# A change to a kernel

A Trainium2 kernel in raw Bass. Each change is traced through the code before it is run; then its result is given, and at the end why.

## The inputs

From the reference program:

~~~python
kernel_name = 'mk_gnn_preln_d2_gnn_r32_8db48f'
~~~

The reference program's inputs, by name, type and shape:

~~~text
x: float32 [625, 512]
src: int32 [10000]
dst: int32 [10000]
edge_type_3: int32 [10000]
node_type_3: int32 [625]
L0_gnn_W_rel: float32 [3, 512, 512]
L0_gnn_b_rel: float32 [3, 512]
L0_gnn_W_self: float32 [3, 512, 512]
L0_gnn_b_self: float32 [3, 512]
L1_gnn_W_qkv: float32 [1536, 512]
L1_gnn_b_qkv: float32 [1536]
L1_gnn_W_ff: float32 [512, 512]
L1_gnn_b_ff: float32 [512]
~~~

## The kernel

This version passes the check below. Parts that the changes do not touch are left out, as marked.

~~~python
from contextlib import ExitStack
import concourse.bass as bass
from concourse import mybir
F32 = mybir.dt.float32
F32R = mybir.dt.float32r
F16 = mybir.dt.float16
F8 = mybir.dt.float8e4
U32 = mybir.dt.uint32
I32 = mybir.dt.int32
ALU = mybir.AluOpType
ACT = mybir.ActivationFunctionType
AX = mybir.AxisListType
P = 128
BIG = 1.0e30
EPS = 1e-5
EXACT16 = 2048
def gnn_kernel(nc, x_d, src_d, dst_d, etype_d, ntype_d, wrel_d, brel_d, wself_d, bself_d,
               wqkv_d, bqkv_d, wff_d, bff_d, out_d):
    N, D = x_d.shape
    E = src_d.shape[0]
    R = wrel_d.shape[0]
    T = wself_d.shape[0]
    DK = 64
    H = D // DK
    KD = D // P
    NT = -(-N // P)
    NP = NT * P
    LAST = N - (NT - 1) * P
    EVEN = LAST // 16 * 16
    EL = 125
    EC = E // EL
    WIN = 32
    NW = NP // WIN
    G, F = 6, 1
    PIPE_FROM, PIPE_OVER = 8, 11
    HALF = NP // 2
    NK = N + N % 2
    KEY_COLS = (HALF, NK - HALF)
    SORTED = NT + T - 1
    SP = SORTED * P
    KEYS = NT * R * WIN
    SCALE = float(DK) ** -0.5
    BG = 32
    BROWS = 2 * BG + R + T
    NS, NPR = 3, 6
    assert (N, D, E, R, T) == (625, 512, 10000, 3, 3) and EC * EL == E
    with ExitStack() as ctx:
        def sb(name, shape, dt):
            return ctx.enter_context(nc.sbuf_tensor(name, shape, dt))
        def sem(name):
            return ctx.enter_context(nc.semaphore(name))
# ... lines 52 to 88 left out
        Z_BYTES = 2 * KD * NP * 4
        W_BYTES = 2 * KD * D * 4
        RAW_BYTES = KD * D * 4
        ARENA = 167936 + NP * 4
        ctx.enter_context(nc.sbuf_tensor("arena", [P, ARENA // 4], F32))
        arena0 = nc.sbuf_base - ARENA
        def place(name, offset, shape, dt):
            return nc.alloc_sbuf_tensor_at(name, shape, dt, offset=arena0 + offset)
# ... lines 97 to 99 left out
        o_r4 = o_raw + 2 * RAW_BYTES + 2048
# ... lines 101 to 105 left out
        h2T = place("h2T", o_z1, [P, 2, KD, NP], F32R)
# ... lines 107 to 127 left out
        bounds = place("bounds", o_r4 + 64000, [1, 3, 32], I32)
        bounds_f = place("bounds_f", o_r4 + 64384, [1, 4, 32], F32)
        tile_iota = place("tile_iota", o_r4 + 61280, [P, 8], F32)
        full = place("full", o_r4 + 61312, [P, NT], F32)
        above = place("above", o_r4 + 61344, [P, T, NT], F32)
        place_f = place("place_f", o_r4 + 61408, [P, NT, T], F32)
        place_n = place("place_n", o_r4 + 61472, [P, NT], F32)
        zero_rows = place("zero_rows", o_ss, [P, D], F32)
        mlog = place("mlog", o_r4 + 43136, [P, 2, 512], F32)
        self_sum = place("self_sum", o_ss, [P, NT, D], F32)
        in0 = place("in0", o_z0, [P, NT, D], F32)
        cnt6 = place("cnt6", o_ss + NT * D * 4, [BROWS, NP], F32R)
        wvT = place("wvT", o_r4, [P, 2, KD, D], F32R)
        wqkT = place("wqkT", o_r4 + 16384, [P, 2, KD, 2 * D], F32R)
        wffT = place("wffT", o_r4 + 49152, [P, 2, KD, D], F32R)
        q_st = place("q_st", o_z0, [P, H, NP], F32R)
        k_hi = place("k_hi", o_z0 + 20480, [P, H, NP], F32R)
        k_lo = place("k_lo", o_z0 + 40960, [P, H, NP], F32R)
        v_sb = place("v_sb", o_z0 + 61440, [P, NT, D], F32)
        qk_f = place("qk_f", o_ss, [P, 2, NP], F32)
        s_sb = place("s_sb", o_ss + 5120, [P, NS, NP], F32)
        p_sb = place("p_sb", o_r4, [P, NPR, NP], F32)
        pT = place("pT", o_z1, [P, NT * H, P], F32)
        msg_f = place("msg_f", o_r4 + 23040, [P, KD, P], F32)
        r_sb = place("r_sb", o_r4 + 25088, [P, KD, P], F32)
        msgT = place("msgT", o_r4 + 27136, [P, 2, 2, KD, P], F32R)
        sorted_d = nc.dram_tensor("sorted_rows", [SP, D], F32, kind="Internal").ap()
        self_d = nc.dram_tensor("self_rows", [SP, D], F32, kind="Internal").ap()
        norm_hl = place("norm_hl", o_r4 + 35328, [P, 2, H, DK], F32R)
        banks = ctx.enter_context(nc.psum_tensor("banks", [P, 8, 512], F32))
# ... lines 158 to 162 left out
        s_bias = sem("s_bias")
# ... lines 164 to 200 left out
        s_ufree = sem("s_ufree")
# ... lines 202 to 209 left out
        s_qk = sem("s_qk")
# ... lines 211 to 215 left out
        s_exp = sem("s_exp")
# ... lines 217 to 230 left out
        def z_units(r):
            return [("z", r, dt, half) for dt in range(KD) for half in range(2)]
        schedule = z_units(0) + z_units(1)
        for it in range(NT):
            schedule += [("gemm", 0, it), ("m", it, 0), ("m", it, 1)]
        schedule += [("cnt", 0, 0), ("cnt", 1, 0)] + z_units(2)
        wt_units = [("wt", g, kt) for g in range(3) for kt in range(KD)]
        for it in range(NT):
            schedule += [("gemm", 1, it)] + wt_units[3 * it:3 * it + 3]
        schedule += [("wt", 3, 0), ("wt", 3, 1)]
        for it in range(NT):
            schedule += [("gemm", 2, it), ("sum", it)]
            if it >= 2:
                schedule.append(("h2T", it - 2, 0))
            schedule.append(("ln", it))
            if it == 0:
                schedule += [("wt", 3, 2), ("wt", 3, 3)]
        schedule += [("v", 0, 0), ("v", 1, 0), ("h2T", 3, 0), ("v", 2, 0), ("h2T", 4, 0), ("v", 3, 0), ("v", 4, 0)]
        EARLY = 2 * (KD - 1)
        for a in range(KD):
            schedule.append(("k", a, 0))
            if a >= 2:
                schedule.append(("exp", 2 * a - 3))
            schedule += [("k", a, 1), ("q", a, 0)]
            if a >= 1:
                schedule += [("score", 2 * a - 2), ("smax", 2 * a - 2)]
            schedule.append(("q", a, 1))
            if a >= 1:
                schedule += [("score", 2 * a - 1), ("smax", 2 * a - 1)]
            schedule.append(("split_q", a))
            if a >= 1:
                schedule.append(("exp", 2 * a - 2))
        schedule.append(("exp", EARLY - 1))
        ATTENTION = ("score", "smax", "exp", "split_q")
        ring = [u for u in schedule if u[0] not in ("gemm", "sum", "ln") + ATTENTION]
        number = {u: n for n, u in enumerate(ring)}
        def bank(u):
            return banks[:, 5 + number[u] % 3, :]
        pipe_side = {w: [] for w in range(NW)}
        pipe_side[PIPE_FROM] += [("turn", 0), ("turn", 1)]
        for t in range(SORTED):
            pipe_side[PIPE_FROM + t * PIPE_OVER // SORTED] += [("self", t)] + [("turn", t + 2)] * (t + 2 < SORTED)
        pipe = [u for w in range(NW) for u in pipe_side[w]]
        pipe_no = {u: n for n, u in enumerate(pipe)}
        def pipe_bank(u):
            return banks[:, 2 + pipe_no[u] % 3, :]
        act_units = [u for u in ring if u[0] in ("z", "wt", "h2T", "q", "k")]
        act_done = {u: n + 1 for n, u in enumerate(act_units)}
        m_units = [u for u in ring if u[0] == "m"]
        def m_cols(part):
            return (0, 4 * P) if part == 0 else (4 * P, P)
        TURN, PV, RB, FF, FF_STEP = 3.2, 2.8, 10.8, 2.2, 0.3
        placed = []
        for n in range(EARLY, NT * H):
            placed += [(n, "score", n), (n + 0.1, "smax", n), (n + 0.7, "exp", n)]
        turn_at = [TURN + 4 * f / NT for f in range(NT * NT * H // 4)]
        for f, at in enumerate(turn_at):
            placed += [(at, "turn", f), (at + 0.1, "fill", f)]
        pv_at = [turn_at[((2 * n + 2) * NT - 1) // 4] + PV for n in range(NT * KD)]
        placed += [(pv_at[n // 2 * 2 + 1], "pv", n) for n in range(NT * KD)]
        for it in range(NT):
            msg_at = max(pv_at[(it + 1) * KD - 1], it * H + RB) + 0.1
            placed += [((it + 1) * H, "norm", it), (it * H + RB, "rb", it)]
            if it < NT - 1:
                placed += [(msg_at, "msg", it * KD + a) for a in range(KD)]
                placed += [(msg_at + FF + FF_STEP * kt, "ff", it * KD + kt) for kt in range(KD)]
                placed.append((msg_at + FF + FF_STEP * (KD - 1) + 0.1, "out", it))
            else:
                pair_at = [max(pv_at[it * KD + a // 2 * 2 + 1], it * H + RB) + 0.1 for a in range(KD)]
                placed += [(pair_at[a], "msg", it * KD + a) for a in range(KD)]
                placed += [(pair_at[-1] + FF_STEP * kt, "ff", it * KD + kt) for kt in range(KD)]
                placed.append((pair_at[-1] + FF_STEP * KD, "out", it))
        attention = [(kind, n) for _, kind, n in sorted(placed, key=lambda step: step[0])]
        KCOPY = [(a, hh) for a in range(KD) for hh in range(2)]
        def turned_weights(g, part, kt):
            if g < 2:
                return wqkT[:, part, kt, g * D:(g + 1) * D]
            return (wvT if g == 2 else wffT)[:, part, kt, :]
        def pv_place(it, a):
            return banks[:, 4, a * P:(a + 1) * P] if it < NT - 1 else banks[:, a, 0:P]
        def split_count(n):
            return 4 * ((n + 1) // 2) + 2 * (n // 2)
        WINDOW_CHUNKS, PICK, PICKED, BOUNDS, EDGE_KEYS, MASKS, BIASES = 3, 6, 7, 10, 11, 14, 16
        BIASES_IN = 9 * 16
        FILLS = 25
        RSUMS, SSUMS = NT * (R - 1), R * (NT - 1)
        b_raw = ybuf[0:BROWS, 0, :]
        block = ctx.enter_context(nc.Block())
        @block.sync
        def _(sp):
            sp.dma_start(edges_i[:, 1, :], dst_d.rearrange("(c p) -> c p", p=EL)).then_inc(s_dst, 16)
            sp.dma_start(edges_i[:, 0, :], src_d.rearrange("(c p) -> c p", p=EL)).then_inc(s_edges, 16)
            sp.wait_ge(s_fill, 2)
            sp.dma_start(xs[:, 0:NT - 1, :], x_d[0:(NT - 1) * P, :].rearrange("(t p) d -> p t d", p=P)
# ... lines 325 to 328 left out
            def self_weights(t):
                sp.dma_start(w_self[:, t * KD * D:(t + 1) * KD * D].rearrange("p (k n) -> p k n", k=KD),
                             wself_d[t].rearrange("(k p) n -> p k n", p=P)).then_inc(s_wself[t], 16)
            self_weights(0)
            sp.wait_ge(s_scat, 16 * NT)
            for half, (t0, t1) in enumerate(((0, 2), (2, SORTED))):
                sp.dma_start(hs[:, t0:t1, :], sorted_d[t0 * P:t1 * P, :].rearrange("(t p) d -> p t d", p=P)
                             ).then_inc(s_hs[half], 16)
            self_weights(1)
            self_weights(2)
            for q in range(R + 4):
# ... lines 340 to 345 left out
                elif q >= 2:
                    sp.wait_ge(s_unit, number[("wt", q - 2 - R, KD - 1)] + 1)
                if q < R:
                    w = wrel_d[q].rearrange("(k p) n -> p k n", p=P)
# ... lines 350 to 363 left out
        def _(pool):
            nc.gpsimd.memset(ntype_i[:], 0).then_inc(s_fill, 1)
            nc.gpsimd.memset(xs[:, NT - 1, :], 0.0).then_inc(s_fill, 1)
            nc.gpsimd.memset(ident[:], 0.0).then_inc(s_fill, 1)
            pool.wait_ge(s_fill, 3)
            nc.gpsimd.affine_select(out=ident[:], in_=ident[:], compare_op=ALU.not_equal, fill=1.0, base=0,
                                    pattern=[[-1, P]], channel_multiplier=1).then_inc(s_fill, 1)
# ... lines 371 to 381 left out
            nc.gpsimd.memset(edge_keys[:], 0.0).then_inc(s_fill, 1)
            pool.wait_ge(s_fill, 4)
            nc.gpsimd.tensor_copy(ident16[:], ident[:]).then_inc(s_fill, 1)
            nc.gpsimd.tensor_copy(ident_r[:], ident[:]).then_inc(s_ident, 1)
# ... lines 386 to 390 left out
            nc.gpsimd.iota(full[:], [[P, NT]], base=0, channel_multiplier=0,
                           allow_small_or_imprecise_dtypes=True).then_inc(s_fill, 1)
            pool.wait_ge(s_fill, 17)
            nc.gpsimd.memset(full[:, 0:1], -1.0).then_inc(s_fill, 1)
            nc.gpsimd.affine_select(out=below[:], in_=ones[:], compare_op=ALU.is_gt, fill=0.0, base=0,
# ... lines 396 to 398 left out
            nc.gpsimd.memset(eps_c[:], EPS).then_inc(s_fill, 1)
            pool.wait_ge(s_fill, 20)
            for r in range(R):
                nc.gpsimd.memset(sel6[:, r, r:BROWS:BG], 1.0).then_inc(s_fill, 1)
            def weights_lo(q, kt):
                pool.wait_ge(s_whi, q + 1)
                nc.gpsimd.tensor_tensor(w_hl[q % 2][:, 1, kt], raw[q % 2][:, kt],
                                        w_hl[q % 2][:, 0, kt].bitcast(F32), ALU.subtract).then_inc(s_wlo, 1)
            pool.wait_ge(s_place, 1)
            pool.wait_ge(s_zero, 16)
            for it in range(NT):
                pool.wait_ge(s_y0, it + 1)
                nc.gpsimd.indirect_dma_start(sorted_d, bass.IndirectOffsetOnAxis(ap=place_u[:, it:it + 1], axis=0),
                                             in0[:, it, :], None).then_inc(s_scat, 16)
            for it in range(NT):
                pool.wait_ge(s_h16hi, it + 1)
                nc.gpsimd.tensor_tensor(h16[:, 1, it, :], in0[:, it, :], h16[:, 0, it, :], ALU.subtract
                                        ).then_inc(s_h16lo, 1)
            for kt in range(KD):
                weights_lo(0, kt)
            pool.wait_ge(s_kept, 16 * SORTED)
            for it in range(NT):
                nc.gpsimd.indirect_dma_start(self_sum[:, it, :], None, self_d,
# ... lines 422 to 425 left out
            for n, u in enumerate(m_units):
                _, it, part = u
                c0, cn = m_cols(part)
                pool.wait_ge(s_ln, n + 1)
                pool.wait_ge(s_ufree, number[u] + 1)
                nc.gpsimd.tensor_tensor(mask_add[:, it, c0:c0 + cn], mask_add[:, it, c0:c0 + cn],
                                        mlog[:, n % 2, 0:cn], ALU.subtract).then_inc(s_mask, 1)
            for kt in range(KD):
                weights_lo(2, kt)
            for it in range(NT):
                pool.wait_ge(s_bias, BIASES_IN)
                pool.wait_ge(s_y, it + 1)
                nc.gpsimd.tensor_tensor(xs[:, it, :], xs[:, it, :], bff_rows[:], ALU.add).then_inc(s_xb, 1)
            pool.wait_ge(s_xb, NT)
            for n, (a, hh) in enumerate(KCOPY):
                pool.wait_ge(s_qk, split_count(2 * a + 1))
                if n:
                    pool.wait_ge(s_kcl, n)
                me, other = 64 * hh, 64 - 64 * hh
                nc.gpsimd.tensor_copy(k_lo[other:other + 64, 2 * a + hh, 0:NK],
                                      k_lo[me:me + 64, 2 * a + hh, 0:NK].bitcast(F32)).then_inc(s_kcl, 1)
            pool.wait_ge(s_kcl, len(KCOPY))
            for n in range(NT * KD):
                it, a = divmod(n, KD)
                pool.wait_ge(s_mhi, n + 1)
                nc.gpsimd.tensor_tensor(msgT[:, it % 2, 1, a], msg_f[:, a], msgT[:, it % 2, 0, a].bitcast(F32),
                                        ALU.subtract).then_inc(s_mlo, 1)
        @block.scalar
        def _(act):
# ... lines 455 to 465 left out
            def weights_hi(q):
                act.wait_ge(s_raw[q % 2], 16 * (q // 2 + 1))
                if q < 2:
                    act.wait_ge(s_pipe, len(pipe))
                else:
                    act.wait_ge(s_gemm, q - 1)
                nc.scalar.activation(w_hl[q % 2][:, 0], raw[q % 2][:], ACT.Copy).then_inc(s_whi, 1)
            def standard_deviation(layer, t0, t1, count):
                act.wait_ge(s_var, count)
                nc.scalar.activation(rstd[:, layer, t0:t1, 0], mv[:, layer, t0:t1, 1], ACT.Sqrt,
                                     bias=eps_c[:]).then_inc(s_std, 1)
            def store_window(w):
                act.wait_ge(s_slot, G * (w + 1))
                nc.scalar.activation(adjT[:, :, :, w * WIN:(w + 1) * WIN],
                                     banks[:, w % 2, 0:NT * R * WIN].rearrange("p (t r i) -> p t r i", t=NT, r=R),
                                     ACT.Copy).then_inc(s_adj, 1)
# ... lines 482 to 489 left out
            def rows0(it):
                nc.scalar.activation(in0[:, it, :], xs[:, it, :], ACT.Relu, bias=shift[:, 0, it:it + 1],
                                     scale=rstd[:, 0, it, 1:2]).then_inc(s_y0, 1)
            def h16_hi(it):
                act.wait_ge(s_y0, it + 1)
                nc.scalar.activation(h16[:, 0, it, :], in0[:, it, :], ACT.Copy).then_inc(s_h16hi, 1)
# ... lines 496 to 499 left out
            def unit_part(u):
                kind = u[0]
                if kind not in ("z", "wt", "h2T", "q", "k"):
                    return
                act.wait_ge(s_unit, number[u] + 1)
                if kind == "h2T":
                    it = u[1]
                    ins = nc.scalar.activation(h2T[:, 0, :, it * P:(it + 1) * P],
                                               bank(u).rearrange("p (k i) -> p k i", k=KD), ACT.Relu)
                elif kind == "z":
                    _, r, dt, half = u
                    if u == ("z", 0, 0, 0):
                        act.wait_ge(s_h16lo, NT)
                    if u == ("z", 1, 0, 0):
                        act.wait_ge(s_kept, 16 * SORTED)
                    ins = nc.scalar.activation(zT[r % 2][:, 0, dt, half * HALF:(half + 1) * HALF],
                                               bank(u)[:, 0:HALF], ACT.Copy)
                elif kind == "wt":
                    _, g, kt = u
                    if u == ("wt", 0, 0):
                        act.wait_ge(s_mask, len(m_units))
                    ins = nc.scalar.activation(turned_weights(g, 0, kt), bank(u), ACT.Copy)
                else:
                    _, a, half = u
                    n = a if kind == "k" else KD + a
                    order = 2 * a + (kind == "q")
                    cn = KEY_COLS[half] if kind == "k" else HALF
                    if order == 0:
                        act.wait_ge(s_keys, BIASES)
                    if order >= 2:
                        act.wait_ge(s_qk, split_count(order - 1))
                    ins = nc.scalar.activation(qk_f[:, order % 2, half * HALF:half * HALF + cn], bank(u)[:, 0:cn],
                                               ACT.Identity, bias=bqk[:, n:n + 1],
                                               scale=-SCALE if kind == "q" else 1.0)
                ins.then_inc(s_uhi, 1)
            def pipe_copy(u):
                kind, t = u
                act.wait_ge(s_pipe, pipe_no[u] + 1)
                if kind == "turn":
                    to = hsT[:, t % 4]
                    if t >= 4:
                        act.wait_ge(s_pipe, pipe_no[("self", t - 4)] + 1)
                    ins = nc.scalar.activation(to, pipe_bank(u).rearrange("p (k i) -> p k i", k=KD), ACT.Copy)
                else:
                    ins = nc.scalar.activation(hs[:, t, :], pipe_bank(u), ACT.Copy)
                ins.then_inc(s_pcopy, 1)
            def exponentials(n):
                it, h = divmod(n, H)
                act.wait_ge(s_smax, n + 1)
                if n >= NPR:
                    act.wait_ge(s_tr, -(-(n - NPR + 1) * NT // 4))
                nc.scalar.activation(p_sb[:, n % NPR, :], s_sb[:, n % NS, :], ACT.Exp, scale=-1.0,
                                     bias=neg_max[:, it, h:h + 1],
                                     accum_out=denom[:, it, h:h + 1]).then_inc(s_exp, 1)
# ... lines 554 to 565 left out
            for u in schedule:
                if u in (("z", 1, 0, 0), ("z", 2, 0, 0)):
                    weights_hi(u[1])
                if u[0] == "m":
                    cn = m_cols(u[2])[1]
                    act.wait_ge(s_mc, n_ln + 1)
                    if n_ln >= 2:
                        act.wait_ge(s_mask, n_ln - 1)
                    nc.scalar.activation(mlog[:, n_ln % 2, 0:cn], mcount[:, n_ln % 2, 0:cn], ACT.Ln
                                         ).then_inc(s_ln, 1)
                    n_ln += 1
                    continue
                if u[0] == "ln":
# ... lines 579 to 581 left out
                    if it >= 2:
                        act.wait_ge(s_unit, number[("h2T", it - 2, 0)] + 1)
                    nc.scalar.activation(ybuf[:, it % 2, :], xs[:, it, :], ACT.Identity, bias=shift[:, 1, it:it + 1],
                                         scale=rstd[:, 1, it, 1:2]).then_inc(s_y, 1)
                    if it == NT - 1:
                        nc.scalar.activation(warm[:, 1:2], eps_c[:], ACT.Exp)
                    continue
                if u[0] == "exp":
                    exponentials(u[1])
                if u[0] in ("gemm", "sum") + ATTENTION:
                    continue
                unit_part(u)
                if u[0] == "k" and u[2] == 1:
                    a = u[1]
                    for hh in range(2):
                        me, other = 64 * hh, 64 - 64 * hh
                        act.wait_ge(s_qk, split_count(2 * a) + hh + 1)
                        nc.scalar.activation(k_hi[other:other + 64, 2 * a + hh, 0:NK],
                                             k_hi[me:me + 64, 2 * a + hh, 0:NK].bitcast(F32), ACT.Copy
                                             ).then_inc(s_kcp, 1)
                if u[0] == "q" and u[2] == 1:
                    a = u[1]
                    act.wait_ge(s_uhi, act_done[u])
                    for hh in range(2):
                        me = 64 * hh
                        nc.scalar.activation(q_st[me:me + 64, 2 * a + hh, :], qk_f[me:me + 64, 1, :],
                                             ACT.Copy).then_inc(s_qhi, 1)
            for step in attention:
                kind, n = step
                if kind == "exp":
                    exponentials(n)
                elif kind == "fill" and n % 2 == 0:
                    act.wait_ge(s_tr, n + 1)
                    if 4 * n + 3 >= NT * H:
                        act.wait_ge(s_pv, (4 * n + 3 - NT * H) // (2 * NT) + 1)
                    nc.scalar.activation(pT[:, 4 * n % (NT * H):4 * n % (NT * H) + 4, :],
                                         banks[:, 5 + n % 2, :].rearrange("p (s i) -> p s i", s=4), ACT.Copy
                                         ).then_inc(s_pta, 1)
# ... lines 620 to 632 left out
        def _(dve):
            links = [0]
            def chain(ins):
                links[0] += 1
                ins.then_inc(s_chain, 1)
                dve.wait_ge(s_chain, links[0])
            nc.vector.memset(b_raw, 0.0).then_inc(s_b0, 1)
            dve.wait_ge(s_dst, 16)
            nc.vector.tensor_reduce(chunk_mm[:, 0:1], edges_i[:, 1, :], AX.X, ALU.min).then_inc(s_keys, 1)
            nc.vector.tensor_reduce(chunk_mm[:, 1:2], edges_i[:, 1, :], AX.X, ALU.max).then_inc(s_keys, 1)
            nc.vector.tensor_scalar(tiles_i[:, 1, :], edges_i[:, 1, :], 5, None, ALU.arith_shift_right)
            dve.wait_ge(s_edges, 32)
# ... lines 645 to 649 left out
            def statistics(layer, it):
                chain(nc.vector.bn_stats(stats[:, it, :], xs[:, it, :]))
                return nc.vector.bn_aggr(mv[:, layer, it, :], stats[:, it, :])
# ... lines 653 to 678 left out
            def window_bounds():
                dve.wait_ge(s_prep, 4)
                brow = banks[0:1, 3, 0:2 * NW]
                chain(nc.vector.tensor_copy(bounds_f[:, 0:2, 0:NW], brow.rearrange("p (b w) -> p b w", b=2)))
                chain(nc.vector.scalar_tensor_tensor(out=bounds_f[:, 2, 0:NW], in0=bounds_f[:, 0, 0:NW], scalar=1.0,
                                                     in1=bounds_f[:, 1, 0:NW], op0=ALU.add, op1=ALU.max))
                chain(nc.vector.tensor_tensor(bounds_f[:, 3, 0:NW], bounds_f[:, 2, 0:NW], bounds_f[:, 0, 0:NW],
                                              ALU.subtract))
                chain(nc.vector.tensor_reduce(bounds_f[:, 3, NW:NW + 1], bounds_f[:, 3, 0:NW], AX.X, ALU.max))
                nc.vector.tensor_copy(bounds[:, 2, 0:NW + 1], bounds_f[:, 3, 0:NW + 1]).then_inc(s_keys, 1)
                nc.vector.tensor_copy(bounds[:, 0, 0:NW], bounds_f[:, 0, 0:NW]).then_inc(s_keys, 1)
                nc.vector.tensor_copy(bounds[:, 1, 0:NW], bounds_f[:, 2, 0:NW]).then_inc(s_keys, 1)
            def chunk_keys():
                nc.vector.tensor_copy(edge_keys[0:EL, :, 0:EC], banks[0:EL, 2, 192:192 + 2 * EC]
                                      .rearrange("p (k c) -> p k c", k=2)).then_inc(s_keys, 1)
            def node_types():
                dve.wait_ge(s_nodes, 32)
                nc.vector.tensor_copy(ntype_f[:], ntype_i[:]).then_inc(s_type, 1)
            def type_masks():
                dve.wait_ge(s_prep, 5)
                for t in range(T):
                    nc.vector.tensor_scalar(type_mask[:, :, t], banks[:, 4, 400:400 + NT], float(t), None,
                                            ALU.is_equal).then_inc(s_type, 1)
# ... lines 702 to 714 left out
            def tile_types():
                chain(nc.vector.tensor_scalar(tile_off[:, 0, :], tile_iota[0:1, :], type_base[0:1, 1:2], None,
                                              ALU.is_ge))
                chain(nc.vector.scalar_tensor_tensor(out=tile_off[:, 1, :], in0=tile_iota[0:1, :],
                                                     scalar=type_base[0:1, 2:3], in1=tile_off[:, 0, :],
                                                     op0=ALU.is_ge, op1=ALU.add))
                nc.vector.tensor_scalar(tile_off_i[:], tile_off[:, 1, :], float(KD * D), None, ALU.mult
                                        ).then_inc(s_place, 1)
            def masks():
                dve.wait_ge(s_fill, FILLS)
                dve.wait_ge(s_type, 1 + T)
                for g in range(3):
                    nc.vector.tensor_copy(mask6[:, :, g * BG + R:g * BG + R + T], type_mask[:]
                                          ).then_inc(s_keys, 1)
            def biases():
                dve.wait_ge(s_prep, 7)
                nc.vector.tensor_copy(bqk[:, 0:KD], banks[:, 5, KD:2 * KD]).then_inc(s_keys, 1)
                nc.vector.tensor_scalar(bqk[:, KD:2 * KD], banks[:, 5, 0:KD], -SCALE, None, ALU.mult
                                        ).then_inc(s_keys, 1)
            def factors(layer, t0, t1):
                chain(nc.vector.reciprocal(rstd[:, layer, t0:t1, 1], rstd[:, layer, t0:t1, 0]))
                nc.vector.scalar_tensor_tensor(out=shift[:, layer, t0:t1], in0=mv[:, layer, t0:t1, 0], scalar=-1.0,
                                               in1=rstd[:, layer, t0:t1, 1], op0=ALU.mult, op1=ALU.mult
                                               ).then_inc(s_factor, 1)
            def one_hots(to_row, to_key, row, key, w):
                nc.vector.tensor_scalar(to_row, iota[:, 0:P], -1.0, row, ALU.add, ALU.is_equal)
                return key_one_hot(to_key, key, w)
            def key_one_hot(to_key, key, w):
                return nc.vector.tensor_scalar(to_key, iota[:], float(KEYS * w), key, ALU.add, ALU.is_equal)
            def hot_group(w):
                par = w % 2
                if w >= 2:
                    dve.wait_ge(s_slot, G * (w - 1))
                nc.vector.tensor_tensor(row_hot[:, par], iota[:, 0:P].unsqueeze(1).broadcast_to([P, G, P]),
                                        picked_row[:, w * G:(w + 1) * G].unsqueeze(2).broadcast_to([P, G, P]),
                                        ALU.is_equal)
                for k in range(G):
                    n = w * G + k
                    key_one_hot(key_hot[:, par, k, :], picked[:, 1, n:n + 1], w).then_inc(s_hot, 1)
# ... lines 754 to 774 left out
            def unit_part(u):
                kind = u[0]
                b = bank(u)
                dve.wait_ge(s_unit, number[u] + 1)
                if u in act_done:
                    dve.wait_ge(s_uhi, act_done[u])
                if kind == "h2T":
                    it = u[1]
                    nc.vector.scalar_tensor_tensor(
                        out=h2T[:, 1, :, it * P:(it + 1) * P], in0=b.rearrange("p (k i) -> p k i", k=KD), scalar=0.0,
                        in1=h2T[:, 0, :, it * P:(it + 1) * P].bitcast(F32), op0=ALU.max, op1=ALU.subtract
                    ).then_inc(s_ufree, 1)
                elif kind == "cnt":
                    half = u[1]
# ... lines 789 to 791 left out
                    nc.vector.tensor_tensor(cnt6[lo_rows, cols], b[lo_rows, 0:HALF],
                                            cnt6[lo_rows, cols].bitcast(F32), ALU.subtract).then_inc(s_ufree, 1)
                elif kind == "z":
                    _, r, dt, half = u
                    cols = slice(half * HALF, (half + 1) * HALF)
                    nc.vector.tensor_tensor(zT[r % 2][:, 1, dt, cols], b[:, 0:HALF],
                                            zT[r % 2][:, 0, dt, cols].bitcast(F32), ALU.subtract
                                            ).then_inc(s_ufree, 1)
                elif kind == "wt":
                    _, g, kt = u
                    nc.vector.tensor_tensor(turned_weights(g, 1, kt), b, turned_weights(g, 0, kt).bitcast(F32),
                                            ALU.subtract).then_inc(s_ufree, 1)
                elif kind == "m":
                    _, it, part = u
                    n = m_units.index(u)
                    c0, cn = m_cols(part)
                    if n >= 2:
                        dve.wait_ge(s_ln, n - 1)
                    nc.vector.tensor_scalar(mcount[:, n % 2, 0:cn], b[:, 0:cn], 1.0, None, ALU.max
                                            ).then_inc(s_mc, 1)
                    nc.vector.tensor_scalar(mask_add[:, it, c0:c0 + cn], b[:, 0:cn], 0.0, BIG,
                                            ALU.is_equal, ALU.mult).then_inc(s_ufree, 1)
                elif kind == "v":
                    jt = u[1]
                    dve.wait_ge(s_bias, BIASES_IN)
                    nc.vector.tensor_tensor(v_sb[:, jt, :], b, bv_rows[:], ALU.add).then_inc(s_ufree, 1)
                elif kind == "q":
                    nc.vector.engine_nop().then_inc(s_ufree, 1)
                else:
                    nc.vector.engine_nop().then_inc(s_ufree, 1)
                    if u[2] == 1:
                        split_k(u[1])
            def split_q(a):
                f = qk_f[:, 1, :]
                for hh in range(2):
                    me, other = 64 * hh, 64 - 64 * hh
                    dve.wait_ge(s_qhi, 2 * a + hh + 1)
                    nc.vector.tensor_tensor(q_st[other:other + 64, 2 * a + hh, :], f[me:me + 64],
                                            q_st[me:me + 64, 2 * a + hh, :].bitcast(F32), ALU.subtract
                                            ).then_inc(s_qk, 1)
            def split_k(a):
                f = qk_f[:, 0, 0:NK]
                for hh in range(2):
                    me = 64 * hh
                    nc.vector.tensor_copy(k_hi[me:me + 64, 2 * a + hh, 0:NK], f[me:me + 64]).then_inc(s_qk, 1)
                for hh in range(2):
                    me = 64 * hh
                    dve.wait_ge(s_qk, split_count(2 * a) + hh + 1)
                    nc.vector.tensor_tensor(k_lo[me:me + 64, 2 * a + hh, 0:NK], f[me:me + 64],
                                            k_hi[me:me + 64, 2 * a + hh, 0:NK].bitcast(F32), ALU.subtract
                                            ).then_inc(s_qk, 1)
            def score_minimum(n):
                it, h = divmod(n, H)
                dve.wait_ge(s_sc, n + 1)
                dve.wait_ge(s_mask, 2 * (it + 1))
                if n >= NS:
                    dve.wait_ge(s_exp, n - NS + 1)
                c = 2 * (n % 2)
                nc.vector.tensor_tensor_reduce(
                    s_sb[:, n % NS, :].rearrange("p (a j) -> p a j", a=2), banks[:, c:c + 2, 0:HALF],
                    mask_add[:, it, :].rearrange("p (a j) -> p a j", a=2), 1.0, 3.0e38, ALU.add, ALU.min,
                    neg_max[:, it, h:h + 1]).then_inc(s_smax, 1)
            dve.wait_ge(s_keys, PICKED)
# ... lines 855 to 891 left out
            def relation_sum(n):
                jt, step = divmod(n, R - 1)
                if step:
                    dve.wait_ge(s_rsum, n)
                nc.vector.tensor_tensor(rel_sum[:, jt, :], adjT[:, jt, 0, :] if step == 0 else rel_sum[:, jt, :],
                                        adjT[:, jt, step + 1, :], ALU.add).then_inc(s_rsum, 1)
            def source_sum(n):
                r, step = divmod(n, NT - 1)
                if step:
                    dve.wait_ge(s_ssum, n)
                nc.vector.tensor_tensor(src_sum[:, r, :], adjT[:, 0, r, :] if step == 0 else src_sum[:, r, :],
                                        adjT[:, step + 1, r, :], ALU.add).then_inc(s_ssum, 1)
# ... lines 904 to 980 left out
        def _(pe):
            mm = nc.tensor.matmul
            PASSES = ((0, 0), (0, 1), (1, 0))
# ... lines 984 to 1010 left out
            def first_chunks(w):
                if w >= 2:
                    pe.wait_ge(s_adj, w - 1)
                for k in range(G):
                    pe.wait_ge(s_hot, w * G + k + 1)
                    mm(banks[:, w % 2, 0:KEYS], row_hot[:, w % 2, k, :], key_hot[:, w % 2, k, :],
                       start=(k == 0), stop=True, skip_group_check=True).then_inc(s_slot, 1)
# ... lines 1018 to 1044 left out
            def pipe_unit(u):
# ... lines 1046 to 1049 left out
                if kind == "turn":
                    pe.wait_ge(s_hs[0 if t < 2 else 1], 16)
                    for kt in range(KD):
                        ins = nc.tensor.transpose(pipe_bank(u)[:, kt * P:(kt + 1) * P], hs[:, t, kt * P:(kt + 1) * P],
                                                  ident[:])
                else:
                    pe.wait_ge(s_wself[min(t, T - 1)], 16)
                    pe.wait_ge(s_pcopy, pipe_no[("turn", t)] + 1)
                    for kt in range(KD):
# ... lines 1059 to 1061 left out
            def take_bank(u):
                if number[u] == 0:
                    pe.wait_ge(s_adj, NW)
                    pe.wait_ge(s_whole, 1)
                    pe.wait_ge(s_keys, BIASES)
                if number[u] >= 3:
                    before = ring[number[u] - 3]
                    if before[0] in ("q", "k"):
                        pe.wait_ge(s_uhi, act_done[before])
                    else:
                        pe.wait_ge(s_ufree, number[u] - 2)
            def unit(u):
                kind = u[0]
# ... lines 1075 to 1116 left out
                    def add(adj, pick, start, stop):
                        for n, (p, jt) in enumerate(pick):
                            ins = mm(b[:, 0:HALF], h16[:, p, jt, feats], adj[:, jt, r, cols],
                                     start=(start and n == 0), stop=(stop and n == len(pick) - 1),
                                     skip_group_check=True)
                        return ins
# ... lines 1123 to 1126 left out
                elif kind == "m":
                    _, it, part = u
                    tiles = range(4) if part == 0 else range(4, NT)
                    items = [(r, jt) for jt in tiles for r in range(R)]
                    if u == m_units[0]:
                        pe.wait_ge(s_rsum, RSUMS)
                    with pe.If(widest > EXACT16 // EL):
                        for adj in (adjT, adjT_res):
                            for n, (r, jt) in enumerate(items):
                                rows = (jt - tiles[0]) * P
                                ins = mm(b[:, rows:rows + P], adj[:, jt, r, it * P:(it + 1) * P], ident16[:],
                                         start=(adj is adjT and n == 0),
                                         stop=(adj is adjT_res and n == len(items) - 1), skip_group_check=True)
                        ins.then_inc(s_unit, 1)
                    with pe.Else():
                        for jt in tiles:
                            rows = (jt - tiles[0]) * P
                            ins = mm(b[:, rows:rows + P], rel_sum[:, jt, it * P:(it + 1) * P], ident16[:],
                                     start=(jt == tiles[0]), stop=(jt == tiles[-1]), skip_group_check=True)
                        ins.then_inc(s_unit, 1)
                    return
                elif kind == "wt":
                    _, g, kt = u
                    q = R + g
                    pe.wait_ge(s_raw[q % 2], 16 * (q // 2 + 1))
                    for o in range(4):
                        ins = nc.tensor.transpose(b[:, o * P:(o + 1) * P], raw[q % 2][:, o, kt * P:(kt + 1) * P],
                                                  ident[:])
                elif kind in ("q", "k"):
                    _, a, half = u
                    o = (D if kind == "k" else 0) + a * P
                    cn = KEY_COLS[half] if kind == "k" else HALF
                    if u == ("k", 0, 0):
                        pe.wait_ge(s_ufree, number[("h2T", NT - 1, 0)] + 1)
                    n = 0
                    for kt in range(KD):
                        for pw, ph in PASSES:
                            ins = mm(b[:, 0:cn], wqkT[:, pw, kt, o:o + P],
                                     h2T[:, ph, kt, half * HALF:half * HALF + cn],
                                     start=(n == 0), stop=(n == 3 * KD - 1))
                            n += 1
                else:
                    pe.wait_ge(s_ufree, number[("h2T", u[1], 0)] + 1)
                    ins = gemm(b, h2T, u[1], wvT, 0, D)
                ins.then_inc(s_unit, 1)
            def gemm(to, lhs, it, weights, c0, cn, start=True):
                n = 0
                for kt in range(KD):
                    for pl, pw in PASSES:
                        ins = mm(to, lhs[:, pl, kt, it * P:(it + 1) * P], weights[:, pw, kt, c0:c0 + cn],
                                 start=(start and n == 0), stop=(n == 3 * KD - 1), skip_group_check=True)
                        n += 1
                return ins
            for w in range(NW):
                if w:
# ... lines 1182 to 1187 left out
                        tile_off_i[0:1, 0:SORTED], engines=(pe.engine,), min_val=0, max_val=(T - 1) * KD * D,
                        skip_runtime_bounds_check_because="the vector engine worked them out")
                for u in pipe_side[w]:
                    pipe_unit(u)
                if w == 6:
                    pe.wait_ge(s_bias, BIASES_IN)
                    nc.tensor.transpose(banks[:, 5, 0:3 * KD], bqkv_r[:], ident[0:3 * KD, 0:3 * KD]
                                        ).then_inc(s_prep, 1)
            all_chunks()
            def scores(n):
                it, h = divmod(n, H)
                if n < H and n % 2 == 0:
                    pe.wait_ge(s_qk, split_count(n + 2))
                    pe.wait_ge(s_qhi, n + 2)
                    pe.wait_ge(s_kcp, n + 2)
                    pe.wait_ge(s_kcl, n + 2)
                if n >= 2:
                    pe.wait_ge(s_smax, n - 1)
                for half in range(2):
                    cols = slice(half * HALF, half * HALF + KEY_COLS[half])
                    for p, k in enumerate((k_hi, k_lo)):
                        ins = mm(banks[:, 2 * (n % 2) + half, 0:KEY_COLS[half]], q_st[:, h, it * P:(it + 1) * P],
                                 k[:, h, cols], start=(p == 0), stop=(p == 1))
                ins.then_inc(s_sc, 1)
            for u in schedule:
                if u[0] in ("sum", "ln", "smax", "exp", "split_q"):
                    continue
                if u[0] == "score":
                    scores(u[1])
                    continue
# ... lines 1218 to 1221 left out
                if it == 0:
                    pe.wait_ge(s_wlo, KD * (r + 1))
                    pe.wait_ge(s_ufree, number[("z", r, KD - 1, 1)] + 1)
                if r == 1:
                    if it == 0:
                        pe.wait_ge(s_blo, 1)
                        pe.wait_ge(s_ufree, number[("cnt", 1, 0)] + 1)
                    mm(banks[:, it, :], cnt6[:, it * P:(it + 1) * P], bhl[:], start=False, stop=False,
                       skip_group_check=True)
                ins = gemm(banks[:, it, :], zT[r % 2], it, w_hl[r % 2], 0, D, start=(r == 0))
                if r == R - 1:
                    ins.then_inc(s_acc, 1)
                elif it == NT - 1:
                    ins.then_inc(s_gemm, 1)
            for step in attention:
                kind, n = step
                if kind == "score":
                    scores(n)
                elif kind == "turn":
                    pe.wait_ge(s_exp, (4 * n + 3) // NT + 1)
                    if n == 0:
                        pe.wait_ge(s_uhi, len(act_units))
                    if n >= 2:
                        pe.wait_ge(s_pta if n % 2 == 0 else s_ptd, n // 2)
                    for i in range(4):
                        h, jt = divmod(4 * n + i, NT)
                        ins = nc.tensor.transpose(banks[:, 5 + n % 2, i * P:(i + 1) * P],
                                                  p_sb[:, h % NPR, jt * P:(jt + 1) * P], ident[:])
                    ins.then_inc(s_tr, 1)
                elif kind == "pv":
                    it, a = divmod(n, KD)
                    f = ((2 * n + 2) * NT - 1) // 4
                    pe.wait_ge(s_pta, (f + 2) // 2)
                    pe.wait_ge(s_ptd, (f + 1) // 2)
                    if a == 0 and it == NT - 1:
                        pe.wait_ge(s_smax, NT * H)
                    elif a == 0 and it >= 1:
                        pe.wait_ge(s_msg, KD * it)
                    for jt in range(NT):
                        for hh in range(2):
                            s = ((2 * n + hh) * NT + jt) % (NT * H)
                            h = 2 * a + hh
                            ins = mm(pv_place(it, a)[64 * hh:64 * hh + 64],
                                     v_sb[:, jt, h * DK:(h + 1) * DK], pT[:, s, :],
                                     start=(jt == 0), stop=(jt == NT - 1), skip_group_check=True)
# ... lines 1267 to 1290 left out
def load_bounds(eng, nc, bounds, row, nw, last):
    _, values = nc.values_load_multi_w_load_instructions(
        bounds[0:1, row, 0:nw], engines=(eng.engine,), min_val=0, max_val=last,
        skip_runtime_bounds_check_because="the vector engine clamped them")
    return values
INPUTS = ["x", "src", "dst", "edge_type_3", "node_type_3", "L0_gnn_W_rel", "L0_gnn_b_rel", "L0_gnn_W_self",
          "L0_gnn_b_self", "L1_gnn_W_qkv", "L1_gnn_b_qkv", "L1_gnn_W_ff", "L1_gnn_b_ff"]
def kernel(**inputs):
# ... lines 1299 to 1303 left out
    for name in INPUTS:
        a = np.ascontiguousarray(inputs[name])
        arrays[f"in_{name}_dram"] = a
        args.append(nc.dram_tensor(f"in_{name}_dram", a.shape, mybir.dt.from_np(a.dtype), kind="ExternalInput").ap())
    shape = inputs["x"].shape
    args.append(nc.dram_tensor("out_0_dram", shape, F32, kind="ExternalOutput").ap())
# ... lines 1310 to 1313 left out
~~~

## The check

Each version is built for the chip and then run in the instruction-level simulator with its race detector on. The run must end, and the outputs must be finite and agree with the reference within bounds. A version can fail by a data race, a semaphore race, a deadlock, NaN or inf, wrong values, a read of memory that it has not written, or a refusal by the build. The simulator fills memory that was never written with NaN and refuses most reads of bytes that still belong to an earlier tile.

## Change 1, to the kernel above

~~~diff
--- before.py
+++ after.py
@@ -137,8 +137,8 @@
         self_sum = place("self_sum", o_ss, [P, NT, D], F32)
         in0 = place("in0", o_z0, [P, NT, D], F32)
         cnt6 = place("cnt6", o_ss + NT * D * 4, [BROWS, NP], F32R)
-        wvT = place("wvT", o_r4, [P, 2, KD, D], F32R)
-        wqkT = place("wqkT", o_r4 + 16384, [P, 2, KD, 2 * D], F32R)
+        wqT, wkT, wvT = (place(name, o_r4 + at * W_BYTES, [P, 2, KD, D], F32R)
+                         for at, name in ((1, "wqT"), (0, "wkT"), (2, "wvT")))
         wffT = place("wffT", o_r4 + 49152, [P, 2, KD, D], F32R)
         q_st = place("q_st", o_z0, [P, H, NP], F32R)
         k_hi = place("k_hi", o_z0 + 20480, [P, H, NP], F32R)
@@ -245,22 +245,21 @@
             schedule.append(("ln", it))
             if it == 0:
                 schedule += [("wt", 3, 2), ("wt", 3, 3)]
-        schedule += [("v", 0, 0), ("v", 1, 0), ("h2T", 3, 0), ("v", 2, 0), ("h2T", 4, 0), ("v", 3, 0), ("v", 4, 0)]
-        EARLY = 2 * (KD - 1)
+        schedule += [("v", 0, 0), ("v", 1, 0), ("h2T", 3, 0), ("v", 2, 0), ("h2T", 4, 0)]
+        schedule += [("k", a, half) for pair in range(0, KD, 2) for half in range(2) for a in (pair, pair + 1)]
+        EARLY = 6
         for a in range(KD):
-            schedule.append(("k", a, 0))
+            schedule.append(("q", a, 0))
             if a >= 2:
-                schedule.append(("exp", 2 * a - 3))
-            schedule += [("k", a, 1), ("q", a, 0)]
-            if a >= 1:
-                schedule += [("score", 2 * a - 2), ("smax", 2 * a - 2)]
+                schedule += [("score", 2 * a - 4), ("smax", 2 * a - 4)]
+            if a == 3:
+                schedule.append(("exp", 0))
             schedule.append(("q", a, 1))
-            if a >= 1:
-                schedule += [("score", 2 * a - 1), ("smax", 2 * a - 1)]
+            if a >= 2:
+                schedule += [("score", 2 * a - 3), ("smax", 2 * a - 3)]
             schedule.append(("split_q", a))
-            if a >= 1:
-                schedule.append(("exp", 2 * a - 2))
-        schedule.append(("exp", EARLY - 1))
+        schedule += [("exp", 1), ("exp", 2), ("v", 3, 0), ("score", 4), ("smax", 4), ("exp", 3), ("score", 5),
+                     ("smax", 5), ("exp", 4), ("v", 4, 0), ("exp", 5)]
         ATTENTION = ("score", "smax", "exp", "split_q")
         ring = [u for u in schedule if u[0] not in ("gemm", "sum", "ln") + ATTENTION]
         number = {u: n for n, u in enumerate(ring)}
@@ -303,13 +302,11 @@
         attention = [(kind, n) for _, kind, n in sorted(placed, key=lambda step: step[0])]
         KCOPY = [(a, hh) for a in range(KD) for hh in range(2)]
         def turned_weights(g, part, kt):
-            if g < 2:
-                return wqkT[:, part, kt, g * D:(g + 1) * D]
-            return (wvT if g == 2 else wffT)[:, part, kt, :]
+            return (wqT, wkT, wvT, wffT)[g][:, part, kt, :]
         def pv_place(it, a):
             return banks[:, 4, a * P:(a + 1) * P] if it < NT - 1 else banks[:, a, 0:P]
         def split_count(n):
-            return 4 * ((n + 1) // 2) + 2 * (n // 2)
+            return 4 * min(n, KD) + 2 * max(n - KD, 0)
         WINDOW_CHUNKS, PICK, PICKED, BOUNDS, EDGE_KEYS, MASKS, BIASES = 3, 6, 7, 10, 11, 14, 16
         BIASES_IN = 9 * 16
         FILLS = 25
@@ -438,7 +435,7 @@
                 nc.gpsimd.tensor_tensor(xs[:, it, :], xs[:, it, :], bff_rows[:], ALU.add).then_inc(s_xb, 1)
             pool.wait_ge(s_xb, NT)
             for n, (a, hh) in enumerate(KCOPY):
-                pool.wait_ge(s_qk, split_count(2 * a + 1))
+                pool.wait_ge(s_qk, split_count(a + 1))
                 if n:
                     pool.wait_ge(s_kcl, n)
                 me, other = 64 * hh, 64 - 64 * hh
@@ -522,13 +519,12 @@
                 else:
                     _, a, half = u
                     n = a if kind == "k" else KD + a
-                    order = 2 * a + (kind == "q")
                     cn = KEY_COLS[half] if kind == "k" else HALF
-                    if order == 0:
+                    if n == 0:
                         act.wait_ge(s_keys, BIASES)
-                    if order >= 2:
-                        act.wait_ge(s_qk, split_count(order - 1))
-                    ins = nc.scalar.activation(qk_f[:, order % 2, half * HALF:half * HALF + cn], bank(u)[:, 0:cn],
+                    if n >= 2:
+                        act.wait_ge(s_qk, split_count(n - 1))
+                    ins = nc.scalar.activation(qk_f[:, n % 2, half * HALF:half * HALF + cn], bank(u)[:, 0:cn],
                                                ACT.Identity, bias=bqk[:, n:n + 1],
                                                scale=-SCALE if kind == "q" else 1.0)
                 ins.then_inc(s_uhi, 1)
@@ -595,7 +591,7 @@
                     a = u[1]
                     for hh in range(2):
                         me, other = 64 * hh, 64 - 64 * hh
-                        act.wait_ge(s_qk, split_count(2 * a) + hh + 1)
+                        act.wait_ge(s_qk, 4 * a + hh + 1)
                         nc.scalar.activation(k_hi[other:other + 64, 2 * a + hh, 0:NK],
                                              k_hi[me:me + 64, 2 * a + hh, 0:NK].bitcast(F32), ACT.Copy
                                              ).then_inc(s_kcp, 1)
@@ -604,7 +600,7 @@
                     act.wait_ge(s_uhi, act_done[u])
                     for hh in range(2):
                         me = 64 * hh
-                        nc.scalar.activation(q_st[me:me + 64, 2 * a + hh, :], qk_f[me:me + 64, 1, :],
+                        nc.scalar.activation(q_st[me:me + 64, 2 * a + hh, :], qk_f[me:me + 64, (KD + a) % 2, :],
                                              ACT.Copy).then_inc(s_qhi, 1)
             for step in attention:
                 kind, n = step
@@ -822,7 +818,7 @@
                     if u[2] == 1:
                         split_k(u[1])
             def split_q(a):
-                f = qk_f[:, 1, :]
+                f = qk_f[:, (KD + a) % 2, :]
                 for hh in range(2):
                     me, other = 64 * hh, 64 - 64 * hh
                     dve.wait_ge(s_qhi, 2 * a + hh + 1)
@@ -830,13 +826,13 @@
                                             q_st[me:me + 64, 2 * a + hh, :].bitcast(F32), ALU.subtract
                                             ).then_inc(s_qk, 1)
             def split_k(a):
-                f = qk_f[:, 0, 0:NK]
+                f = qk_f[:, a % 2, 0:NK]
                 for hh in range(2):
                     me = 64 * hh
                     nc.vector.tensor_copy(k_hi[me:me + 64, 2 * a + hh, 0:NK], f[me:me + 64]).then_inc(s_qk, 1)
                 for hh in range(2):
                     me = 64 * hh
-                    dve.wait_ge(s_qk, split_count(2 * a) + hh + 1)
+                    dve.wait_ge(s_qk, 4 * a + hh + 1)
                     nc.vector.tensor_tensor(k_lo[me:me + 64, 2 * a + hh, 0:NK], f[me:me + 64],
                                             k_hi[me:me + 64, 2 * a + hh, 0:NK].bitcast(F32), ALU.subtract
                                             ).then_inc(s_qk, 1)
@@ -1154,14 +1150,14 @@
                                                   ident[:])
                 elif kind in ("q", "k"):
                     _, a, half = u
-                    o = (D if kind == "k" else 0) + a * P
+                    weights = wqT if kind == "q" else wkT
                     cn = KEY_COLS[half] if kind == "k" else HALF
-                    if u == ("k", 0, 0):
-                        pe.wait_ge(s_ufree, number[("h2T", NT - 1, 0)] + 1)
+                    if a == 0 and kind == "k":
+                        pe.wait_ge(s_ufree, number[("h2T", 2 if half == 0 else NT - 1, 0)] + 1)
                     n = 0
                     for kt in range(KD):
                         for pw, ph in PASSES:
-                            ins = mm(b[:, 0:cn], wqkT[:, pw, kt, o:o + P],
+                            ins = mm(b[:, 0:cn], weights[:, pw, kt, a * P:(a + 1) * P],
                                      h2T[:, ph, kt, half * HALF:half * HALF + cn],
                                      start=(n == 0), stop=(n == 3 * KD - 1))
                             n += 1
@@ -1197,7 +1193,7 @@
             def scores(n):
                 it, h = divmod(n, H)
                 if n < H and n % 2 == 0:
-                    pe.wait_ge(s_qk, split_count(n + 2))
+                    pe.wait_ge(s_qk, split_count(KD + n // 2 + 1))
                     pe.wait_ge(s_qhi, n + 2)
                     pe.wait_ge(s_kcp, n + 2)
                     pe.wait_ge(s_kcl, n + 2)
@@ -1239,8 +1235,9 @@
                     scores(n)
                 elif kind == "turn":
                     pe.wait_ge(s_exp, (4 * n + 3) // NT + 1)
-                    if n == 0:
+                    if n < 2:
                         pe.wait_ge(s_uhi, len(act_units))
+                        pe.wait_ge(s_ufree, max(number[u] for u in ring if number[u] % 3 == n) + 1)
                     if n >= 2:
                         pe.wait_ge(s_pta if n % 2 == 0 else s_ptd, n // 2)
                     for i in range(4):
~~~

### Trace

**Step 1. The diff, in order.**
- Placement: `wqkT` is split. `wkT` sits at `o_r4`+0, `wqT` at +16384, `wvT` at +32768.
- Schedule: k units come in pairs before all q units; `("v",3,0)` and `("v",4,0)` move last; scores and exps shift; `EARLY` stays 6.
- `turned_weights` picks one of four tensors. `split_count` changes to 4 per k, then 2 per q.
- Pool: KCOPY waits `split_count(a + 1)`.
- ACT: `qk_f` slot n % 2, waits `split_count(n - 1)`; k_hi copy waits `4 * a + hh + 1`; q_st copy reads slot (KD+a)%2.
- DVE: `split_q` and `split_k` use the new slots and counts.
- PE: k/q weights by name; h2T wait split by half; `scores` wait changed; turns 0 and 1 wait on `s_uhi` and `s_ufree`.

**Step 2. Bytes of the weights.** `W_BYTES` = 2·4·512·4 = 16384, so the three tensors fill 0..49152 and meet `wffT` at 49152. Total space is unchanged. g=1 now writes 0..16384 in units 4..7 instead of g=2 in units 8..11. Could an older tenant of that range still be read? Every wt unit follows `z_units(2)`, `m` and `cnt` in `schedule`. ACT's write waits `s_unit` of a later PE unit, and `("wt", 0, 0)` also waits `s_mask` for all 10 m units, which frees `mlog` at 43136..47232. The tenants placed in the left-out lines cannot be listed; the printed gemm phases read zT, w_hl and cnt6, none placed in this range by a printed line.

**Step 3. Later tenants.** `p_sb` takes 0..15360, inside `wkT`. Does exp 0 overwrite weights still being read? exp 0 waits `s_smax` 1, which waits `s_sc` 1, whose matmul is after all eight k units on PE. The Trainium skill (TensorE) states that matmuls start and complete in program order, so the k reads are over. `msg_f` and `r_sb` (23040..27136) cover `wqT`. `msgT` reaches 35328 and `norm_hl` 39424, so both enter `wvT`, which v 4 reads. The norm of tile 0 belongs after exp 7, whose score is in `attention`, behind v 4 on PE; msg needs pv, later still. These overlays are ordered.

**Step 4. Ring numbers.** z 0,1: 0..15; m: 16..25; cnt: 26,27; z 2: 28..35; wt: 36..51; h2T 0..2: 52..54; v0 55, v1 56, h2T3 57, v2 58, h2T4 59; k 60..67; q 68..75; v3 76; v4 77. k00 needs `s_ufree` 58 through `take_bank`, as 57 is h2T3. v3 (76) replaces 73 = q21 and waits its `s_uhi`; v4 replaces 74 = q30 likewise. DVE never reads the bank of a q or k, only a nop, so `s_uhi` frees it.

**Step 5. k reads of h2T.** k00 waits for h2T 2. Half 0 is columns 0..319, tiles 0, 1 and half of 2: enough. k01 waits for h2T 4, covering 320..625; k11 and the q units follow on PE. The same `s_ufree` value (55 at least) lies beyond every wt unit, and DVE's part follows ACT's `s_uhi`, so both parts of `wkT` and `wqT` are written.

**Step 6. The qk_f slots.** Units go k00 (slot 0), k10 (slot 1), k01, k11. DVE runs split_k(0) at k01, `s_qk` 4; split_k(1) at k11, 8. k20, n=2, waits `split_count(1)` = 4, so slot 0 is free. k30 waits 8. q00, n=4, waits 12: split_k(2) done. q10 waits 16. q20, n=6, waits 18: split_q(0) done. q30 waits 20. ACT's own q_st reads of the slot come before its rewrite with DVE's split waiting on `s_qhi` in between. Each half 1 repeats its half 0 wait.

**Step 7. Semaphore counts.** In split_k(a), increments 4a+1 and 4a+2 are the k_hi copies; the waits `4 * a + hh + 1` give 1,2 / 5,6 / 9,10 / 13,14. Pool needs 4(a+1), after the k_lo writes. `scores(0)` waits 18, `scores(2)` 20, `scores(4)` 22, `scores(6)` 24, each equal to the matching split_q; `s_qhi`, `s_kcp` and `s_kcl` n+2 cover both heads. All `s_qk` increments come from DVE in one order, so no wait has two sources.

**Step 8. Can the new order lock?** After k01 ACT waits `s_qk` 1; DVE needs only k00, k10 and k01 of `s_uhi`, already given. At a=2, smax 0 waits score 0, which waits 18; split_q(0) came earlier on DVE. At a=3, smax 3 waits `s_exp` 1, and exp 0 is queued on ACT before q31, needing only smax 0. PE score 3 waits `s_smax` 2. smax 4 waits `s_exp` 2, where exp 1 needs smax 1. smax 5 waits exp 2, which needs smax 2. PE score 5 waits `s_smax` 4, given by smax 3. exp 3, 4, 5 need smax 3, 4, 5, all queued earlier. Nothing circular appears.

**Step 9. Late v units.** Who protects v_sb tiles 3 and 4 before pv? pv 0 has f = 2 and waits `s_ptd` 1, from DVE's odd fill in `attention`, queued behind v4; the DVE loop is left out. The Trainium skill (PSUM) calls VectorE's queue strict FIFO, and that increment sits on the later fill itself. v3 and v4 also read h2T, which `pT` overwrites: the fills wait `s_tr`, a transpose behind v4 on PE. `bv_rows` is placed in left-out lines, so its lifetime is not visible.

**Step 10. Banks 5 to 7 at the change of phase.** Turn 0 uses bank 5: last user q31 (75), covered by `s_uhi` len(act_units). Turn 1 uses bank 6: last user v3 (76), read by DVE. The new wait is max number + 1 = 77, exactly its evacuation. Bank 7 holds v4, evacuated by DVE; its later users are left out. Turn 3 already waits `s_ptd` 1, behind v4's read on DVE, and rb stands at 10.8, after turn 3 at 5.6.

**Step 11. Operands and values.** bqk column n keeps k first; g=0 is q in both versions, matching `wqT`. Engines, dtypes and partition offsets do not change. `EARLY` 6 matches scores 0..5 in `schedule`, each once.

**Step 12. Weighing.** No fault follows from the printed lines. The riskiest new access is turn 1 writing bank 6 while DVE could still read v3, closed by `pe.wait_ge(s_ufree, max(number[u] for u in ring if number[u] % 3 == n) + 1)`. What remains is unseen placement, chiefly `bv_rows` and the tenants of `o_r4`. The forecast is a pass.

Verdict before the run: it passes the check (chance of passing: 85 in 100).

### Result

The version passed the check. It also gave the right result on a Trainium2 chip.

## Why change 1 passed

A near version failed with a data race:

~~~text
PsumBankConflict: PSUM bank conflict (core 0): PE WRITE(banks) and the earlier DVE READ(banks) both use PSUM bank 6, partitions 0-31, and nothing orders them: the earlier instruction is DVE instruction #375 and engine PE is only synchronized with DVE instructions through #372.
Prior Instruction I-2540 : DVE TensorTensor wait:S[s_bias]>=144 out=[dt.float32@v_sb_97_set+1536:[[2560, 128], [1, 512]]] in=[dt.float32@banks_set+3072:[[4096, 128], [1, 512]], dt.float32@bv_rows_set:[[512, 128], [1, 512]]] op=AluOpType.add  update:S[s_ufree]++1
[cut]
~~~

From that version to this one:

~~~diff
--- before.py
+++ after.py
@@ -1236,6 +1236,7 @@
                 elif kind == "turn":
                     pe.wait_ge(s_exp, (4 * n + 3) // NT + 1)
-                    if n == 0:
+                    if n < 2:
                         pe.wait_ge(s_uhi, len(act_units))
+                        pe.wait_ge(s_ufree, max(number[u] for u in ring if number[u] % 3 == n) + 1)
                     if n >= 2:
                         pe.wait_ge(s_pta if n % 2 == 0 else s_ptd, n // 2)
~~~

The weakest place is PSUM bank 6 where the ring hands over to `turn`. `("v", 3, 0)` is now ring unit 76. Since 76 % 3 = 1, its bank is 5 + 1 = 6. DVE empties it by adding `bv_rows` into `v_sb[:, 3, :]`. Turn 1 writes `banks[:, 5 + n % 2, ...]`, also bank 6.

Before turn 1, `s_exp` needs 2 and `s_uhi` covers only ACT's copies. PE's last `s_smax` wait is 4, in `scores(5)`, and smax 3 meets it, ahead of v3 on DVE. `scores(6)`, which waits for smax 4, comes after turn 1. So PE needs `pe.wait_ge(s_ufree, max(...) + 1)`, which is 77 for n = 1: v3's own increment.

The near version lacked that line. Its message names DVE's TensorTensor into `v_sb_97_set+1536` (3·512, tile 3) reading bank 6, with PE synchronised only through DVE #372 and the read being #375. The writing PE instruction is cut from the message; turn 1 is the likely one.

In the kernel before the change, units 75 to 77 were `("k", 3, 1)`, `("q", 3, 0)` and `("q", 3, 1)`, all emptied by ACT, so `s_uhi` at turn 0 was enough. The deciding rule, that two engines must not use one bank and quadrant unordered, is in the Trainium skill on PSUM and in the message.

The trace in hindsight. The forecast was right. Step 10 decided it: it found bank 6's last user v3 (76), its DVE read, and the wait of 77 that closes it. The near run confirms this is a real hazard. Recounted: ring numbers 60..67, 68..75, 76 and 77, the `s_qk` waits 4 to 24 and the overlay bytes all hold. Steps 2, 9 and 10 left doubts on unprinted lines: other tenants of `o_r4`, the lifetime of `bv_rows`, the DVE loop and bank 7's later users. The pass settles these for this version in the simulator, and the chip gave the right result.

To carry over. When units are reordered in a rotating set of PSUM banks, recompute which engine empties each bank last before the next phase, and check that the next phase waits on that engine's semaphore for every bank it reuses.
